# A change to a kernel

A Trainium2 kernel in raw Bass. Each change is traced through the code before it is run; then its result is given, and at the end why.

## The inputs

From the reference program:

~~~python
kernel_name = 'mk_decoder_postln_d1_seqx_r4_838ca9'
~~~

The reference program's inputs, by name, type and shape:

~~~text
x: float32 [2, 512, 1024]
ctx_4096: float32 [2, 1024, 1024]
L0_attn_in_proj_w: float32 [1024, 4096]
L0_attn_conv_w: float32 [2048, 4]
L0_attn_conv_b: float32 [2048]
L0_attn_x_proj_w: float32 [96, 2048]
L0_attn_dt_proj_w: float32 [2048, 64]
L0_attn_dt_bias: float32 [2048]
L0_attn_A_log: float32 [2048, 16]
L0_attn_D_param: float32 [2048]
L0_attn_out_proj_w: float32 [1024, 2048]
L0_attn_dt_ln_w: float32 [64]
L0_attn_B_ln_w: float32 [16]
L0_attn_C_ln_w: float32 [16]
L0_xattn_Wq: float32 [1536, 1024]
L0_xattn_Wk: float32 [384, 1024]
L0_xattn_Wv: float32 [384, 1024]
L0_xattn_Wo: float32 [1024, 1536]
L0_ffn_w1: float32 [3584, 1024]
L0_ffn_w1_scale: float32 [28, 8]
L0_ffn_w3: float32 [3584, 1024]
L0_ffn_w3_scale: float32 [28, 8]
L0_ffn_w2: float32 [1024, 3584]
L0_ffn_w2_scale: float32 [8, 28]
~~~

## The kernel

This version passes the check below. Parts that the changes do not touch are left out, as marked.

~~~python
from contextlib import ExitStack
import numpy as np
import concourse.bass as bass
from concourse import mybir
F32 = mybir.dt.float32
F32R = mybir.dt.float32r
ALU = mybir.AluOpType
ACT = mybir.ActivationFunctionType
AX_X = mybir.AxisListType.X
P = 128
B, L, H = 2, 512, 1024
TOK = B * L
HT = H // P
DIN, NS, R, KC = 2048, 16, 64, 4
IT = DIN // P
E = R + 2 * NS
CTX = 1024
NH, KV, HD = 16, 4, 96
# ... lines 19 to 29 left out
class Phase:
    def __init__(self, nc):
        self.nc, self.banks, self.sems = nc, ExitStack(), []
    def bank(self, name, shape):
        return self.banks.enter_context(self.nc.psum_tensor(name, shape, F32))
    def sem(self, name):
        self.sems.append(self.nc.alloc_semaphore(name))
        return self.sems[-1]
# ... lines 38 to 42 left out
class Arena:
    def __init__(self, nc, phase, at=BASE):
        self.nc, self.phase, self.at = nc, phase, at
    def __call__(self, name, shape, dt=F32):
        size = 4
        for n in shape[1:]:
            size *= n
        size = (size + 31) // 32 * 32
        assert self.at + size <= TOP, (self.phase, name, self.at + size - TOP)
        t = self.nc.alloc_sbuf_tensor_at(f"{self.phase}_{name}", list(shape), dt, offset=self.at)
        self.at += size
        return t
def f32(ap):
    return ap.bitcast(F32)
# ... lines 57 to 60 left out
def mamba_in(nc, res, d, xc):
    sb = Arena(nc, "in")
    def sem(n):
        return res.sem("in_" + n)
# ... lines 65 to 67 left out
    x_lo = Arena(nc, "in")("x_lo", [P, HT, TOK], F32R)
# ... lines 69 to 80 left out
    eps = sb("eps", [E, 1])
    meanw = sb("meanw", [E, E])
    zero = sb("zero", [P, P], F32R)
    over = Arena(nc, "in_over", sb.at)
# ... lines 85 to 91 left out
    assert sb.at <= TOP - 4 * B * IT * L
    ps = [res.bank(f"in_ps{s}", [P, B, L]) for s in range(2)]
    ps_dt = [res.bank(f"in_ps_dt{s}", [P, B, L]) for s in range(2)]
# ... lines 95 to 115 left out
    with nc.Block() as block:
        @block.sync
        def _(sp):
# ... lines 119 to 131 left out
            sp.dma_start(meanw[:], d["mean_w"]).then_inc(par_ld, 16)
# ... lines 133 to 138 left out
            with sp.Fori(0, IT // 2) as j:
# ... lines 140 to 147 left out
            with sp.Fori(IT // 2 + 1, IT - 1) as j:
# ... lines 149 to 172 left out
        def _(act):
            def split_w(s, load):
                act.wait_ge(w_ld[s], load)
                nc.scalar.activation(w_hi[s][:], w[s][:], ACT.Copy).then_inc(w_hi_done, 1)
# ... lines 177 to 183 left out
            act.sem_inc(left, 1)
            split_w(0, 16)
            for k in range(HT):
                act.wait_ge(x_ld[k], 16)
                nc.scalar.activation(x_hi[:, k], x[:, k], ACT.Copy).then_inc(x_hi_done, 1)
            act.wait_ge(init_done, 3)
            with act.Fori(0, IT // 2) as j:
                for s in range(2):
# ... lines 192 to 195 left out
                    nc.scalar.activation(xz[s][:, :, KC - 1:], ps[s][:], ACT.Copy).then_inc(left, 1)
# ... lines 197 to 201 left out
                    nc.scalar.activation(xc_hi[s][:], xc4[:, :, m, :], ACT.Copy).then_inc(xc_hi_done, 1)
# ... lines 203 to 205 left out
            nc.scalar.activation(ssm, ps_xp, ACT.Copy).then_inc(ssm_done, 1)
# ... lines 207 to 210 left out
            nc.scalar.activation(rms, ps_ms, ACT.Sqrt, bias=eps[:, 0:1]).then_inc(rms_done, 1)
# ... lines 212 to 225 left out
            with act.Fori(IT // 2 + 1, IT - 1) as j:
# ... lines 227 to 240 left out
        def _(dve):
            def split_w(s, n):
                dve.wait_ge(w_hi_done, n)
                nc.vector.tensor_tensor(w_lo[s][:], w[s][:], f32(w_hi[s][:]), ALU.subtract).then_inc(w_lo_done, 1)
            for s in range(2):
                nc.vector.memset(xz[s][:, :, 0:KC - 1], 0.0).then_inc(init_done, 1)
            nc.vector.memset(eps[:], RMS_EPS).then_inc(init_done, 1)
# ... lines 248 to 253 left out
            for k in range(HT):
                dve.wait_ge(x_hi_done, k + 1)
                nc.vector.tensor_tensor(x_lo[:, k], x[:, k], f32(x_hi[:, k]), ALU.subtract).then_inc(x_lo_done, 1)
            dve.wait_ge(par_ld, 16 * 8)
            with dve.Fori(0, IT // 2) as j:
                for s in range(2):
# ... lines 260 to 263 left out
                    nc.vector.tensor_tensor(xpw_lo[s][:], xpw[:, m, :], f32(xpw_hi[s][:]),
                                            ALU.subtract).then_inc(xpw_done, 1)
# ... lines 266 to 275 left out
                    nc.vector.tensor_tensor(xc_lo[s][:], xc4[:, :, m, :], f32(xc_hi[s][:]),
                                            ALU.subtract).then_inc(xc_lo_done, 1)
# ... lines 278 to 284 left out
            def softplus(i):
# ... lines 286 to 289 left out
                for s in range(2):
                    dve.wait_ge(one_done, i + s + 1)
                    nc.vector.tensor_tensor(dd[s][:], ee[s][:], dd[s][:], ALU.subtract).then_inc(rest_done, 1)
# ... lines 293 to 299 left out
            with dve.Fori(IT // 2 + 1, IT - 1) as j:
# ... lines 301 to 309 left out
        def _(pool):
            pool.wait_ge(par_ld, 16 * 8)
            pool.wait_ge(zeroed, 5)
            with pool.Fori(0, IT // 2) as j:
# ... lines 314 to 318 left out
        def _(pe):
            def main(m, s):
                pe.wait_ge(w_lo_done, m + 1)
                pe.wait_ge(left, m)
                for k in range(HT):
                    pe.wait_ge(x_lo_done, k + 1)
                    for b in range(B):
                        c = slice(b * L, (b + 1) * L)
# ... lines 327 to 340 left out
            with pe.Fori(0, IT // 2) as j:
# ... lines 342 to 360 left out
            with pe.Fori(IT // 2 + 1, IT) as j:
# ... lines 362 to 365 left out
def mamba_scan(nc, res, d, xc):
    sb = Arena(nc, "scan")
    def sem(n):
        return res.sem("scan_" + n)
# ... lines 370 to 380 left out
    assert KF == SB and NU <= NIT - 2
# ... lines 382 to 397 left out
    assert sb.at <= TOP - 4 * NIT * L
    ps_a = [res.bank(f"scan_ps_a{s}", [P, 2, L]) for s in range(SB)]
    ps_y = res.bank("scan_ps_y", [P, L])
    ps_k = res.bank("scan_ps_k", [P, KC_TOK])
# ... lines 402 to 413 left out
    def blocks(eng, body):
        body(0, 0, None, None)
        with eng.Fori(0, NKC) as j:
            for s in range(SB):
                body(SB * j + s + 1, (s + 1) % SB, j, s)
        with eng.Fori(NKC, (NIT - 2) // SB) as j:
# ... lines 420 to 422 left out
    with nc.Block() as block:
        @block.sync
        def _(sp):
# ... lines 426 to 452 left out
            def blocks_with_keys(first, last):
                with sp.Fori(first, last) as j:
# ... lines 455 to 485 left out
            with sp.Fori(NKC, (NIT - 2) // SB - 1) as j:
# ... lines 487 to 500 left out
        def _(act):
            def diagonal(it, s):
                nc.scalar.activation(d_diag[s][:], ident[:], ACT.Copy, scale=d_p[:, bass.ds(it, 1)]).then_inc(diag_done, 1)
            def store_keys(c, i):
                act.wait_ge(k_mm, KF * c + i + 1)
                act.wait_ge(k_st, 16 * (KF * c + i))
                nc.scalar.activation(kb[:], ps_k[:], ACT.Copy).then_inc(kb_done, 1)
# ... lines 508 to 531 left out
            nc.scalar.activation(a_neg[:], a_exp[:], ACT.Copy, scale=-1.0).then_inc(a_done, 1)
# ... lines 533 to 536 left out
        def _(dve):
# ... lines 538 to 541 left out
            def after(it, s):
# ... lines 543 to 545 left out
                nc.vector.tensor_tensor(yb[s][:], ps_y[:], sz[s][:], ALU.mult).then_inc(epi_done, 1)
            def body(it, s, chunk, tile):
                first = isinstance(it, int) and it == 0
                for k in range(NK):
# ... lines 550 to 558 left out
                    if not (first and k == 0):
                        times_c(n - 1, (slot - 1) % SB, (k - 1) % NK)
                    if k == 2 and not first:
                        after(it - 1, (s - 1) % SB)
            for free, count in ((scanned, 2 * SL), (g_ready, SB)):
                dve.sem_inc(free, count)
# ... lines 565 to 569 left out
        def _(pool):
# ... lines 571 to 587 left out
        def _(pe):
            def body(it, s, chunk, tile):
# ... lines 590 to 599 left out
                nc.tensor.matmul(ps_y[:], d_diag[s][:], xc[:, it], start=True, stop=False)
                for k in range(NK):
                    pe.wait_ge(g_ready, SB + NK * it + k + 1)
                    for h in range(2):
                        last = nc.tensor.matmul(ps_y[:], ident[:], g[(2 * s + k) % SB][:, h], start=False,
# ... lines 605 to 611 left out
            pe.sem_inc(summed, SB + 1)
            pe.wait_ge(par_ld, 16 * 5)
            blocks(pe, body)
class Norm:
    def __init__(self, nc, res, phase, v, mean_w, eps, sq, std, rstd, ps_mean, ps_var, summed=False, shared=0, like=None):
        def sem(n):
            return res.sem(f"{phase}_ln_{n}")
        self.nc, self.v, self.summed = nc, v, summed
        self.mean_w, self.eps = mean_w, eps
        self.sq = sq
        self.std, self.rstd = std, rstd
        self.total, self.sq_total = std, rstd
# ... lines 624 to 634 left out
    def constants(self):
        self.nc.vector.memset(self.mean_w[:], 1.0 / H).then_inc(self.const_set, 1)
        self.nc.vector.memset(self.eps[:, 0:1], LN_EPS).then_inc(self.const_set, 1)
# ... lines 638 to 650 left out
    def mean(self, pe, adds=HT):
        pe.wait_ge(self.const_set, 2)
        pe.wait_ge(self.total_done, adds)
        for b in range(self.parts):
            last = self.nc.tensor.matmul(self.ps_mean[:, b], self.mean_w[:], self.total[:, b], start=True, stop=True)
# ... lines 656 to 663 left out
    def center_tile(self, dve, m):
        dve.wait_ge(self.mean_done, 1)
        self.nc.vector.tensor_tensor(self.tile(m), self.tile(m), self.ps_mean, ALU.subtract).then_inc(self.c_done, 1)
# ... lines 667 to 671 left out
    def variance(self, pe):
        if self.summed:
            pe.wait_ge(self.sq_used, HT)
            for b in range(self.parts):
                last = self.nc.tensor.matmul(self.ps_var[:, b], self.mean_w[:], self.sq_total[:, b], start=True, stop=True)
        else:
            for m in range(HT):
                pe.wait_ge(self.sq_done, m + 1)
                for b in range(self.parts):
                    last = self.nc.tensor.matmul(self.ps_var[:, b], self.mean_w[:], self.sq[m % 2][:, b],
# ... lines 682 to 685 left out
    def table(self, act):
        act.wait_ge(self.const_set, 2)
        self.nc.scalar.activation(self.eps[:, 1:2], self.eps[:, 0:1], ACT.Sqrt).then_inc(self.const_set, 1)
# ... lines 689 to 694 left out
    def root(self, act):
        act.wait_ge(self.var_done, 1)
        self.nc.scalar.activation(self.std[:], self.ps_var, ACT.Sqrt, bias=self.eps[:, 0:1]).then_inc(self.std_done, 1)
    def scale(self, dve):
        dve.wait_ge(self.std_done, 1)
        self.nc.vector.reciprocal(self.rstd[:], self.std[:]).then_inc(self.rstd_done, 1)
# ... lines 701 to 703 left out
        for m in range(self.by_vector):
            self.nc.vector.tensor_tensor(self.tile(m), self.tile(m), self.rstd[:], ALU.mult).then_inc(self.out_done, 1)
    def pool(self, pool):
        pool.wait_ge(self.rstd_done, 1)
        pool.wait_ge(self.c_done, HT)
        for m in range(self.by_vector, HT):
            self.nc.gpsimd.tensor_tensor(self.tile(m), self.tile(m), self.rstd[:], ALU.mult).then_inc(self.out_pool, 1)
# ... lines 711 to 721 left out
def project_norm_qkv(nc, res, d):
    sb = Arena(nc, "mid")
    def sem(n):
        return res.sem("mid_" + n)
    KT = IT
    NSTEP = B * KT
# ... lines 728 to 739 left out
    raw_at = Arena(nc, "mid_raw", sb.at)
    wraw = [raw_at(f"w{s}", [P, HT, KW]) for s in range(2)]
    norm_at = Arena(nc, "mid_norm", sb.at)
# ... lines 743 to 745 left out
    mean_w, eps = sb("mean_w", [P, P]), sb("eps", [P, 2])
    sq = [norm_at(f"sq{s}", [P, B, L]) for s in range(2)]
    std, rstd = norm_at("std", [P, B, L]), norm_at("rstd", [P, B, L])
    h_hi0, h_lo0 = sb("h_hi0", [P, HT, L], F32R), sb("h_lo0", [P, HT, L], F32R)
    second = Arena(nc, "mid_second", sb.at)
# ... lines 751 to 753 left out
    a_hi = [sb(f"a_hi{s}", [P, L], F32R) for s in range(2)]
    a_lo = [sb(f"a_lo{s}", [P, L], F32R) for s in range(2)]
# ... lines 756 to 758 left out
    ps = res.bank("mid_ps", [P, 8, L])
    ps_k, ps_v, ps_q = ps[:, 0:2], ps[:, 2:4], ps[:, 4:8].rearrange("p (s b) l -> p s b l", s=2)
    ln = Norm(nc, res, "mid", v, mean_w, eps, sq, std, rstd, ps[:, 4:6], ps[:, 6:8], summed=True)
    a_ld = [sem(f"a_ld{s}") for s in range(2)]
    w_ld = [sem(f"w_ld{s}") for s in range(2)]
    v_ld, h_ld = sem("v_ld"), sem("h_ld")
# ... lines 765 to 778 left out
    def steps(eng, body, between):
        for i, (first, last) in enumerate(((0, 3), (3, 5), (5, KT // 2 - 1))):
            with eng.Fori(first, last) as j:
# ... lines 782 to 784 left out
        for n in range(KT - 2, KT + 1):
            body(n, n % 2)
        between[3]()
        body(KT + 1, 1)
        with eng.Fori(KT // 2 + 1, NSTEP // 2) as j:
# ... lines 790 to 796 left out
    with nc.Block() as block:
        @block.sync
        def _(sp):
            def load(n, s):
                sp.dma_start(w[s][:], d["w_out"][n % KT]).then_inc(w_ld[s], 16)
                sp.dma_start(a[s][:], d["y"][n]).then_inc(a_ld[s], 16)
            for s in range(2):
                load(s, s)
            def next_steps(first, last):
                with sp.Fori(first, last) as j:
                    for s in range(2):
                        sp.wait_ge(lo_done, 2 * (2 * j + s) + 2)
                        load(2 * j + s + 2, s)
# ... lines 810 to 815 left out
            for m in range(HT):
                if m % 4 == 0:
                    next_steps(5 + m // 4, 6 + m // 4)
                sp.dma_start(v[:, m], d["x_t"][m]).then_inc(v_ld, 16)
# ... lines 820 to 823 left out
            ln.sync(sp, lambda m: d["x1"][m])
# ... lines 825 to 830 left out
            with sp.Fori(0, QF // 2 - 1) as j:
# ... lines 832 to 843 left out
        def _(act):
            def step(n, s):
                act.wait_ge(used, n)
                act.wait_ge(w_ld[s], 16 * (n // 2 + 1))
                nc.scalar.activation(w_hi[s][:], w[s][:], ACT.Copy).then_inc(hi_done, 1)
                act.wait_ge(a_ld[s], 16 * (n // 2 + 1))
                nc.scalar.activation(a_hi[s][:], a[s][:], ACT.Copy).then_inc(hi_done, 1)
            def split_w(b):
                act.wait_ge(wraw_ld[b], 16)
                nc.scalar.activation((wk_hi, wv_hi)[b][:], wraw[b][:], ACT.Copy).then_inc(kv_hi_done, 1)
            def split(q):
# ... lines 855 to 860 left out
                nc.scalar.activation(h_hi[q % 2][:], src, ACT.Copy).then_inc(h_hi_done, 1)
            def place(q):
                return (q // CC, q % CC * L) if q < B * CC else (q - B * CC, CTX)
            def keys(q):
                b, t0 = place(q)
                for i in range(KF):
# ... lines 867 to 870 left out
                    nc.scalar.activation(kb[n % 2][:], ps_k[:, n % 2], ACT.Copy).then_inc(kb_done, 1)
                    act.wait_ge(kb_done, n + 3)
                    act.dma_start(d["k"][b, i * P:(i + 1) * P, t0:t0 + L], kb[n % 2][:]).then_inc(k_st[n % 2], 16)
            def values(q):
                b, t0 = place(q)
                for i in range(VT):
# ... lines 877 to 882 left out
                    nc.scalar.activation(vb[n % 2][:], ps_v[:, n % 2, 0:KW], ACT.Copy).then_inc(vb_done, 1)
# ... lines 884 to 888 left out
            def split_wq(m, s):
                act.wait_ge(wq_ld[s], 16 * (m // 2) + 16)
                nc.scalar.activation(wq_hi[s][:], wq[s][:], ACT.Copy).then_inc(wq_hi_done, 1)
            def query(m, s):
                act.wait_ge(q_mm, m + 1)
                act.wait_ge(q_st[s], 16 * (m // 2))
                nc.scalar.activation(qb[s][:], ps_q[:, s], ACT.Copy).then_inc(qb_done, 1)
            for free in (kb_done, vb_done, qb_done):
                act.sem_inc(free, 2)
# ... lines 898 to 909 left out
            with act.Fori(0, QF // 2 - 1) as j:
# ... lines 911 to 916 left out
        def _(dve):
            def step(n, s):
                dve.wait_ge(hi_done, 2 * n + 1)
                nc.vector.tensor_tensor(w_lo[s][:], w[s][:], f32(w_hi[s][:]), ALU.subtract).then_inc(lo_done, 1)
                dve.wait_ge(hi_done, 2 * n + 2)
                nc.vector.tensor_tensor(a_lo[s][:], a[s][:], f32(a_hi[s][:]), ALU.subtract).then_inc(lo_done, 1)
            def split_w(b):
                dve.wait_ge(kv_hi_done, b + 1)
                nc.vector.tensor_tensor((wk_lo, wv_lo)[b][:], wraw[b][:], f32((wk_hi, wv_hi)[b][:]),
                                        ALU.subtract).then_inc(kv_lo_done, 1)
            def split(q):
                dve.wait_ge(h_hi_done, q + 1)
                src = h[:] if q < B * CC else latent(q)
                nc.vector.tensor_tensor(h_lo[q % 2][:], src, f32(h_hi[q % 2][:]), ALU.subtract).then_inc(h_lo_done, 1)
            def add(b):
                dve.wait_ge(used, KT * (b + 1) + 1)
                dve.wait_ge(v_ld, 16 * HT)
# ... lines 934 to 952 left out
            with dve.Fori(0, QF // 2) as j:
                for s in range(2):
                    dve.wait_ge(wq_hi_done, 2 * j + s + 1)
                    nc.vector.tensor_tensor(wq_lo[s][:], wq[s][:], f32(wq_hi[s][:]), ALU.subtract).then_inc(wq_lo_done, 1)
        @block.tensor
        def _(pe):
            def step(n, s, start=False, stop=False):
                pe.wait_ge(lo_done, 2 * n + 2)
                for m in range(HT):
                    if start and n > 0:
                        pe.wait_ge(v_done, m + 1)
                    c = slice(m * P, (m + 1) * P)
                    last = three_passes(nc, ps[:, m], w_hi[s][:, c], w_lo[s][:, c], a_hi[s][:], a_lo[s][:], start, stop)
                last.then_inc(used, 1)
            def keys(q):
                s = q % 2
                pe.wait_ge(h_lo_done, q + 1)
                for i in range(KF):
                    n = KF * (q - B * CC) + i
                    pe.wait_ge(kb_done, n + 1)
                    c = slice(i * P, (i + 1) * P)
# ... lines 974 to 977 left out
            def values(q, part):
                s = q % 2
                pe.wait_ge(h_lo_done, q + 1)
                for i in part:
                    pe.wait_ge(vb_done, VT * q + i + 1)
                    c = slice(i * P, (i + 1) * P)
# ... lines 984 to 987 left out
            pe.sem_inc(used, 1)
            for b in range(B):
                step(KT * b, 0, start=True)
                step(KT * b + 1, 1)
                with pe.Fori(KT // 2 * b + 1, KT // 2 * (b + 1) - 1) as j:
                    for s in range(2):
                        step(2 * j + s, s)
                step(KT * b + KT - 2, 0)
                step(KT * b + KT - 1, 1, stop=True)
# ... lines 997 to 1011 left out
            with pe.Fori(0, QF // 2) as j:
# ... lines 1013 to 1020 left out
def attention(nc, res, d):
    sb = Arena(nc, "at")
    def sem(n):
        return res.sem("at_" + n)
# ... lines 1025 to 1048 left out
    ps_mx = res.bank("at_ps_mx", [P, NB, L])
    ps_s = [res.bank(f"at_ps_s{s}", [P, L]) for s in range(2)]
    ps_o = [res.bank(f"at_ps_o{s}", [P, L]) for s in range(2)]
    ps_t = res.bank("at_ps_t", [HD + 1, L])
# ... lines 1053 to 1063 left out
    def heads(eng, body):
        with eng.Fori(0, NW // 2) as j:
# ... lines 1066 to 1069 left out
    with nc.Block() as block:
        @block.sync
        def _(sp):
# ... lines 1073 to 1077 left out
            def store(hd, s):
                sp.wait_ge(on_done, 3 * hd + 3)
                sp.dma_start(d["attn"][hd], on[s][:]).then_inc(on_st[s], 16)
# ... lines 1081 to 1101 left out
        def _(act):
            def split_kv(w, s, part):
                act.wait_ge(kv_ld, 32 * (w + 1))
                if part < 3:
                    c = slice(part * L, (part + 1) * L)
                    nc.scalar.activation(k_hi[s][0:HD, c], k[:, c], ACT.Copy).then_inc(kv_hi_done, 1)
                else:
                    c = slice((part - 3) * ST // 3, (part - 2) * ST // 3)
                    nc.scalar.activation(v_hi[s][:, c, 0:HD], v[:, c], ACT.Copy).then_inc(kv_hi_done, 1)
            def queries(hd, s):
                act.wait_ge(q_ld[s % 2], 16 * (hd // 2 + 1))
                nc.scalar.activation(q_hi[s][0:HD], q[s % 2][:], ACT.Copy).then_inc(q_hi_done, 1)
            def row(hd, s):
                act.wait_ge(t_mm, hd + 1)
                nc.scalar.activation(q_hi[s][HD:HD + 1], ps_t[HD:HD + 1], ACT.Copy).then_inc(row_done, 1)
            def body(hd, w, g, s):
                for t in range(ST):
# ... lines 1119 to 1124 left out
                    nc.scalar.activation(p_hi[t % NSL][:], p[t % NSL][:], ACT.Copy).then_inc(p_hi_done, 1)
# ... lines 1126 to 1132 left out
            act.sem_inc(exp_done, 2)
# ... lines 1134 to 1142 left out
        def _(dve):
            def split_kv(w, s):
                dve.wait_ge(kv_hi_done, 6 * w + 6)
                nc.vector.tensor_tensor(k_lo[s][:], k[:], f32(k_hi[s][0:HD]), ALU.subtract).then_inc(kv_lo_done, 1)
                nc.vector.tensor_tensor(v_lo[s][:, :, 0:HD], v[:], f32(v_hi[s][:, :, 0:HD]),
                                        ALU.subtract).then_inc(kv_lo_done, 1)
            def queries(hd, s):
                dve.wait_ge(q_hi_done, hd + 1)
                nc.vector.tensor_tensor(q_lo[s][:], q[s % 2][:], f32(q_hi[s][0:HD]), ALU.subtract).then_inc(q_lo_done, 1)
# ... lines 1152 to 1193 left out
        def _(pool):
            def body(hd, w, g, s):
                for t in range(ST):
# ... lines 1197 to 1199 left out
                    nc.gpsimd.tensor_tensor(p_lo[t % NSL][:], p[t % NSL][:], f32(p_hi[t % NSL][:]),
                                            ALU.subtract).then_inc(p_lo_done, 1)
            pool.sem_inc(p_lo_done, NSL)
            heads(pool, body)
        @block.tensor
        def _(pe):
# ... lines 1206 to 1219 left out
                last.then_inc(t_mm, 1)
            def scores(hd, t, e, s):
                pe.wait_ge(exp_done, ST * hd + t + 1)
                c = slice(t * P, (t + 1) * P)
                nc.tensor.matmul(ps_s[t % 2][:], k_hi[s][:, c], q_hi[e][:], start=True, stop=False)
                nc.tensor.matmul(ps_s[t % 2][:], k_hi[s][0:HD, c], q_lo[e][:], start=False, stop=False)
                nc.tensor.matmul(ps_s[t % 2][:], k_lo[s][:, c], q_hi[e][0:HD], start=False, stop=True).then_inc(s_mm, 1)
            def values(bank, t, s):
                three_passes(nc, ps_o[bank][:], v_hi[s][:, t], v_lo[s][:, t], p_hi[t % NSL][:], p_lo[t % NSL][:],
                             t == 0, t == ST - 1).then_inc(pv_mm, 1)
            def body(hd, w, g, s):
                e = g % 2
                pe.wait_ge(row_done, hd + 1)
                pe.wait_ge(q_lo_done, hd + 1)
                if g == 0:
                    pe.wait_ge(kv_lo_done, 2 * w + 2)
                for t in range(ST):
                    scores(hd, t, g, s)
                    pe.wait_ge(p_lo_done, NSL + ST * hd + t - LAG + 1)
                    if t < LAG:
                        values(1 - e, ST + t - LAG, s if g else 1 - s)
                    else:
                        if t == LAG:
                            pe.wait_ge(on_done, 3 * hd)
                        values(e, t - LAG, s)
                    if t in (0, 2, 5, 7):
                        nw = w + 1 if g == G - 1 else w
                        maximum(hd + 1, nw, (g + 1) % NQ, 1 - s if g == G - 1 else s, (0, 2, 5, 7).index(t))
                    if t == 10:
                        transposes(hd + 1)
            pe.wait_ge(id_ld, 16)
            pe.wait_ge(set_done, SET)
            nc.tensor.matmul(ps_o[1][:], v_hi[1][:, 0], p_hi[NSL - 1][:], start=True, stop=False).then_inc(before_done, 1)
            pe.sem_inc(pv_mm, NSL - LAG)
            for i in range(QT):
                maximum(0, 0, 0, 0, i)
            transposes(0)
            heads(pe, body)
            for t in range(ST - LAG, ST):
                pe.wait_ge(p_lo_done, NSL + ST * (NHD - 1) + t + 1)
                values(1, t, 1)
def attention_out_feed_forward(nc, res, d, attn, out):
    KT = NH * HD // P
    KH = KT // 2
    NLB = 2 * HT
    sb = Arena(nc, "ff")
    def sem(n):
        return res.sem("ff_" + n)
    attn_at = Arena(nc, "ff_attn", sb.at)
    a_hi, a_lo = zip(*((attn_at(f"a_hi{b}", [P, KT, L], F32R), attn_at(f"a_lo{b}", [P, KT, L], F32R)) for b in range(B)))
    x_hi, x_lo = zip(*((sb(f"x_hi{b}", [P, HT, L], F32R), sb(f"x_lo{b}", [P, HT, L], F32R)) for b in range(B)))
    assert HT <= KT
    h_hi, h_lo = sb("h_hi", [P, CF, B, L], F32R), sb("h_lo", [P, CF, B, L], F32R)
    assert attn_at.at <= sb.at
    y = sb("y", [P, HT, TOK])
    wo_at = Arena(nc, "ff_wo", sb.at)
    wo = [wo_at(f"wo{s}", [P, KH, P]) for s in range(2)]
    wo_hi = [wo_at(f"wo_hi{s}", [P, KH, P], F32R) for s in range(2)]
# ... lines 1278 to 1294 stand in the diff
                    rstd[:, one], mean_bank, var_bank, **how)
    ps_o = [ps_y[s][:, 0] for s in range(2)]
    ln_x = [norm("ao0", 0, ps_y[0][:, 1:2], ps_y[1][:, 1:2], summed=True, shared=5)]
# ... lines 1298 to 1306 stand in the diff
    sc_ld = sem("sc_ld")
    w_ld = [sem(f"w_ld{s}") for s in range(4)]
    w2_ld = [sem(f"w2_ld{s}") for s in range(2)]
    x_hi_done, x_lo_done = ([sem(f"x_{part}_done{b}") for b in range(B)] for part in ("hi", "lo"))
    ws_done, w_hi_done, w_lo_done = sem("ws_done"), sem("w_hi_done"), sem("w_lo_done")
    w2s_done, w2_hi_done, w2_lo_done = sem("w2s_done"), sem("w2_hi_done"), sem("w2_lo_done")
    g_mm, u_mm, y_mm = sem("g_mm"), sem("u_mm"), sem("y_mm")
    sg_done, hf_done, h_hi_done, h_lo_done, y_done = (sem("sg_done"), sem("hf_done"), sem("h_hi_done"),
                                                      sem("h_lo_done"), sem("y_done"))
    with nc.Block() as block:
        @block.sync
        def _(sp):
# ... lines 1319 to 1339 stand in the diff
            for n in range(NLB, B * NLB):
                next_wo(n, n % 2)
            sp.wait_ge(wo_used, B * NLB)
            load_w(1, 1)
            for s in range(2):
                sp.dma_start(w2[s][:], d["w_2"][s]).then_inc(w2_ld[s], 16)
            def chunk(c, tiles, pairs):
                for f in range(tiles):
                    sp.wait_ge(w_lo_done, 2 * (CF * c + f) + 2)
                    load_w(CF * c + f + 2, f % 2)
                with sp.Fori(0, pairs) as j:
                    for s in range(2):
                        sp.wait_ge(w2_lo_done, HT * c + 2 * j + s + 1)
                        sp.dma_start(w2[s][:], d["w_2"][HT * c + 2 * j + s + 2]).then_inc(w2_ld[s], 16)
            with sp.Fori(0, FC - 1) as c:
                chunk(c, CF, HT // 2)
            chunk(FC - 1, CF - 2, HT // 2 - 1)
            for b in range(B):
                ln_y[b].sync(sp, lambda m: out[m, :, b * L:(b + 1) * L])
            for b in range(B):
                ln_y[b].wait_stored(sp)
        @block.scalar
        def _(act):
            def split_w(f, e):
                for i in range(2):
                    n = 2 * f + i
                    act.wait_ge(ws_done, n + 1)
                    act.wait_ge((g_mm, u_mm)[i], f)
                    nc.scalar.activation(w_hi[2 * i + e][:], w[2 * i + e][:], ACT.Copy).then_inc(w_hi_done, 1)
            def split_w2(n, s):
                act.wait_ge(w2s_done, n + 1)
                act.wait_ge(y_mm, n)
                nc.scalar.activation(w2_hi[s][:], w2[s][:], ACT.Copy).then_inc(w2_hi_done, 1)
            def split_wo(n, s):
                act.wait_ge(wo_ld[s], 16 * (n // 2 + 1))
                nc.scalar.activation(wo_hi[s][:], wo[s][:], ACT.Copy).then_inc(wo_hi_done, 1)
            def split_x(b):
# ... lines 1377 to 1393 stand in the diff
                split_wo(NLB + n, n % 2)
                if 3 <= n < 3 + HT:
                    ln_x[0].squares(act, [n - 3])
                if n == 3 + HT + 1:
                    ln_x[0].root(act)
            for i in range(2):
                act.wait_ge(ws_done, i + 1)
                nc.scalar.activation(w_hi[2 * i][:], w[2 * i][:], ACT.Copy).then_inc(w_hi_done, 1)
            split_x(0)
            ln_x[1].squares(act, range(HT))
            ln_x[1].root(act)
            split_x(1)
            def chunk(c, last=False):
                for f in range(CF):
                    ff = CF * c + f
                    if f < CF - 1:
                        split_w(ff + 1, 1 - f % 2)
                    else:
                        for s in range(2):
                            split_w2(HT * c + s, s)
                    act.wait_ge(g_mm, ff + 2)
                    act.wait_ge(hf_done, ff)
                    nc.scalar.activation(sg[:], ps_g[:], ACT.Silu).then_inc(sg_done, 1)
                    act.wait_ge(hf_done, ff + 1)
                    act.wait_ge(y_mm, HT * c + 1)
                    nc.scalar.activation(h_hi[:, f], hf[:], ACT.Copy).then_inc(h_hi_done, 1)
                with act.Fori(0, HT // 2 - 1) as j:
                    for s in range(2):
                        split_w2(HT * c + 2 * j + s + 2, s)
                if not last:
                    split_w(CF * c + CF, 0)
            with act.Fori(0, FC - 1) as c:
                chunk(c)
            chunk(FC - 1, last=True)
            ln_y[0].table(act)
            for b in range(B):
                ln_y[b].squares(act, range(HT))
            for b in range(B):
                ln_y[b].root(act)
        @block.vector
        def _(dve):
            def scale_w(f, e):
                for i in range(2):
                    slot = 2 * i + e
                    dve.wait_ge(w_ld[slot], 16 * (f // 2 + 1))
                    sc = scales[i][:, bass.ds(f * HT, HT)].unsqueeze(2).to_broadcast([P, HT, P])
                    nc.vector.tensor_tensor(w[slot][:], w[slot][:], sc, ALU.mult).then_inc(ws_done, 1)
            def rest_w(f, e):
                for i in range(2):
                    slot = 2 * i + e
                    dve.wait_ge(w_hi_done, 2 * f + i + 1)
                    nc.vector.tensor_tensor(w_lo[slot][:], w[slot][:], f32(w_hi[slot][:]),
                                            ALU.subtract).then_inc(w_lo_done, 1)
            def scale_w2(n, s):
                dve.wait_ge(w2_ld[s], 16 * (n // 2 + 1))
                sc = scales[2][:, bass.ds(n * CF, CF)].unsqueeze(2).to_broadcast([P, CF, P])
                nc.vector.tensor_tensor(w2[s][:], w2[s][:], sc, ALU.mult).then_inc(w2s_done, 1)
            def rest_w2(n, s):
                dve.wait_ge(w2_hi_done, n + 1)
                nc.vector.tensor_tensor(w2_lo[s][:], w2[s][:], f32(w2_hi[s][:]), ALU.subtract).then_inc(w2_lo_done, 1)
            def add_y(c, m, s):
                dve.wait_ge(y_mm, HT * c + m + 2)
                c = y[:, m].rearrange("p (b l) -> p b l", b=B)
                nc.vector.tensor_tensor(c, c, ps_y[s], ALU.add).then_inc(y_done, 1)
            def split_wo(n, s):
                dve.wait_ge(wo_hi_done, n + 1)
                nc.vector.tensor_tensor(wo_lo[s][:], wo[s][:], f32(wo_hi[s][:]), ALU.subtract).then_inc(wo_lo_done, 1)
            def add_o(b, m, s):
                dve.wait_ge(wo_used, NLB * b + 2 * m + 2)
                c = ln_x[b].tile(m)
                nc.vector.tensor_tensor(c, c, ps_o[s].unsqueeze(1), ALU.add).then_inc(v_done, 1)
                dve.wait_ge(v_done, HT * b + m + 1)
                ln_x[b].add(dve, m)
            def split_x(b):
                for m in range(HT):
# ... lines 1469 to 1492 stand in the diff
                split_wo(NLB + n, n % 2)
                if 3 <= n < 3 + HT:
                    ln_x[0].center_tile(dve, n - 3)
                if 4 <= n < 4 + HT:
                    ln_x[0].add_square(dve, n - 4)
                if n % 2:
                    add_o(1, n // 2 - 1, 1 - n // 2 % 2)
                if n == 4 + HT:
                    ln_x[0].scale(dve)
            rest_w(0, 0)
            split_x(0)
            add_o(1, HT - 1, 1)
            ln_x[1].center(dve)
            ln_x[1].scale(dve)
            split_x(1)
            def chunk(c, last=False):
                for f in range(CF):
                    ff = CF * c + f
                    if f < CF - 1:
                        scale_w(ff + 1, 1 - f % 2)
                        rest_w(ff + 1, 1 - f % 2)
                    else:
                        for s in range(2):
                            scale_w2(HT * c + s, s)
                            rest_w2(HT * c + s, s)
                    dve.wait_ge(sg_done, ff + 1)
                    dve.wait_ge(u_mm, ff + 2)
                    dve.wait_ge(h_lo_done, ff)
                    nc.vector.tensor_tensor(hf[:], sg[:], ps_u[:], ALU.mult).then_inc(hf_done, 1)
                    dve.wait_ge(h_hi_done, ff + 1)
                    nc.vector.tensor_tensor(h_lo[:, f], hf[:], f32(h_hi[:, f]), ALU.subtract).then_inc(h_lo_done, 1)
                if last:
                    for b in range(B):
                        ln_y[b].setup()
                    for m in range(HT):
                        if m + 2 < HT:
                            scale_w2(HT * c + m + 2, m % 2)
                        add_y(c, m, m % 2)
                        if m + 2 < HT:
                            rest_w2(HT * c + m + 2, m % 2)
                        dve.wait_ge(y_done, HT * c + m + 2)
                        for b in range(B):
                            ln_y[b].add(dve, m)
                    return
                with dve.Fori(0, HT // 2 - 1) as j:
                    for s in range(2):
                        n = HT * c + 2 * j + s
                        scale_w2(n + 2, s)
                        add_y(c, 2 * j + s, s)
                        rest_w2(n + 2, s)
                scale_w(CF * c + CF, 0)
                rest_w(CF * c + CF, 0)
                for s in range(2):
                    add_y(c, HT - 2 + s, s)
            with dve.Fori(0, FC - 1) as c:
                chunk(c)
            chunk(FC - 1, last=True)
            for b in range(B):
                ln_y[b].center(dve)
            for b in range(B):
                ln_y[b].scale(dve)
        @block.gpsimd
        def _(pool):
            for ln in (*ln_x, *ln_y):
                ln.pool(pool)
        @block.tensor
        def _(pe):
            def product_o(b, m, bank, s):
# ... lines 1561 to 1567 stand in the diff
            def product(ps, slot, batches=range(B)):
                for k in range(HT):
                    for b in batches:
                        pe.wait_ge(x_lo_done[b], k + 1)
                        last = three_passes(nc, ps[:, b], w_hi[slot][:, k], w_lo[slot][:, k], x_hi[b][:, k],
                                            x_lo[b][:, k], k == 0, k == HT - 1)
                return last
            def down(c, m, s):
                n = HT * c + m
                pe.wait_ge(w2_lo_done, n + 1)
                pe.wait_ge(y_done, n)
                for k in range(CF):
                    pe.wait_ge(h_lo_done, CF * c + k + 1)
                    for b in range(B):
                        last = three_passes(nc, ps_y[s][:, b], w2_hi[s][:, k], w2_lo[s][:, k], h_hi[:, k, b],
                                            h_lo[:, k, b], k == 0, k == CF - 1)
                last.then_inc(y_mm, 1)
            for free in (g_mm, u_mm, y_mm):
                pe.sem_inc(free, 1)
            def chunk(c, tiles):
                for f in tiles:
                    ff = CF * c + f
                    pe.wait_ge(w_lo_done, 2 * ff + 1)
                    pe.wait_ge(sg_done, ff)
                    product(ps_g, f % 2).then_inc(g_mm, 1)
                    pe.wait_ge(w_lo_done, 2 * ff + 2)
                    pe.wait_ge(hf_done, ff)
                    product(ps_u, 2 + f % 2).then_inc(u_mm, 1)
                with pe.Fori(0, HT // 2) as j:
                    for s in range(2):
                        down(c, 2 * j + s, s)
            for m in range(2):
                for s in range(2):
                    product_o(0, m, m, s)
            with pe.Fori(1, HT // 2) as j:
                for t in range(2):
                    pe.wait_ge(v_done, 2 * j + t - 1)
                    for s in range(2):
                        product_o(0, 2 * j + t, t, s)
            for m in range(HT):
                pe.wait_ge(v_done, HT + m - 1)
                for s in range(2):
                    product_o(1, m, m % 2, s)
                    if (m, s) == (0, 1):
                        ln_x[0].mean(pe)
                    if 2 * m + s == 2 + HT:
                        ln_x[0].variance(pe)
            ln_x[1].mean(pe)
            pe.wait_ge(w_lo_done, 1)
            product(ps_g, 0, [0])
            ln_x[1].variance(pe)
            pe.wait_ge(w_lo_done, 2)
            product(ps_u, 2, [0])
            product(ps_g, 0, [1]).then_inc(g_mm, 1)
            product(ps_u, 2, [1]).then_inc(u_mm, 1)
            chunk(0, range(1, CF))
            with pe.Fori(1, FC) as c:
                chunk(c, range(CF))
            for b in range(B):
# ... lines 1627 to 1629 left out
def decoder_layer(nc, d):
    for name, shape in (("bc", [B, 2 * NS, L]), ("sz", [B * IT, P, L]), ("dt", [B * IT, P, L]), ("y", [B * IT, P, L]), ("x1", [HT, P, TOK]),
                        ("q", [B, NH * HD, L]), ("k", [B, KV * HD, S]), ("v", [B, KV, P, ST, HD]), ("attn", [B * NH + 1, HD, L])):
        d[name] = nc.dram_tensor(name, shape, F32, kind="Internal").ap()
    xc = nc.alloc_sbuf_tensor_at("xc", [P, B * IT, L], F32, offset=TOP - 4 * B * IT * L)
    attn = d["attn"][1:].rearrange("(b h) e l -> b (h e) l", b=B).rearrange("b (i p) l -> i p b l", p=P)
    def phase(f, *args):
        res = Phase(nc)
        f(nc, res, *args)
        res.release()
# ... lines 1640 to 1643 left out
    phase(attention_out_feed_forward, d, attn, d["out"])
def kernel(**inputs):
# ... lines 1646 to 1656 left out
    arrays = {
# ... lines 1658 to 1674 left out
        "w_o": tiles(a[q + "Wo"], HT, NH * HD // P, split=2),
# ... lines 1676 to 1682 left out
        "mean_w": ((group[:, None] == group[None, :]) / np.repeat([R, NS, NS], [R, NS, NS])[:, None]).astype(np.float32),
# ... lines 1684 to 1691 left out
~~~

## The check

Each version is built for the chip and then run in the instruction-level simulator with its race detector on. The run must end, and the outputs must be finite and agree with the reference within bounds. A version can fail by a data race, a semaphore race, a deadlock, NaN or inf, wrong values, a read of memory that it has not written, or a refusal by the build. The simulator fills memory that was never written with NaN and refuses most reads of bytes that still belong to an earlier tile. The race detector takes semaphore waits and drains, with what follows from them, as order. Queue order serves between TensorE's matmuls and transposes, except in the row-tile case below; on another engine it does not order a compute instruction's write after an earlier compute instruction's read, whatever the distance. It also counts as data races, when nothing orders them, two engines on one PSUM bank and 32-partition quadrant, reads included; two matmuls from different row tiles of one tiling mode into one bank and quadrant; and two Pool instructions in which different Q7 cores both read or both write the same 16 partitions, the cores being counted from each operand's start partition. A wait on an engine's compute instruction covers its earlier compute instructions. Most reads of SBUF or PSUM bytes last written under another tensor's name are refused, padding included.

## Change 1, to the kernel above

~~~diff
--- before.py
+++ after.py
@@ -1278,17 +1278,24 @@
     wo_lo = [wo_at(f"wo_lo{s}", [P, KH, P], F32R) for s in range(2)]
     w, w_hi, w_lo = [None] * 4, [None] * 4, [None] * 4
     for s in (1, 3, 0, 2):
+        if s == 0:
+            raw1 = Arena(nc, "ff_raw1", sb.at)("a_raw", [P, KT, L])
         w[s] = sb(f"w{s}", [P, HT, P])
         w_hi[s], w_lo[s] = sb(f"w_hi{s}", [P, HT, P], F32R), sb(f"w_lo{s}", [P, HT, P], F32R)
         assert s != 3 or wo_at.at <= sb.at
+    raw_at = sb.at
     w2 = [sb(f"w2_{s}", [P, CF, P]) for s in range(2)]
     w2_hi = [sb(f"w2_hi{s}", [P, CF, P], F32R) for s in range(2)]
     w2_lo = [sb(f"w2_lo{s}", [P, CF, P], F32R) for s in range(2)]
     sg = sb("sg", [P, B, L])
     hf = sb("hf", [P, B, L])
+    ps_y = [res.bank(f"ff_ps_y{s}", [P, B, L])[:] for s in range(2)]
+    std, rstd = sb("std", [P, B, L]), sb("rstd", [P, B, L])
+    raw0 = Arena(nc, "ff_raw0", raw_at)("a_raw", [P, KT, L])
+    assert raw_at + 4 * KT * L <= sb.at and KT * L <= 2 * 3 * HT * P
+    a_raw = (raw0, raw1)
     scales = [sb(f"scale{n}", [P, FT * HT]) for n in range(3)]
-    ps_y = [res.bank(f"ff_ps_y{s}", [P, B, L])[:] for s in range(2)]
-    mean_w, eps, std, rstd = sb("mean_w", [P, P]), sb("eps", [P, 2]), sb("std", [P, B, L]), sb("rstd", [P, B, L])
+    mean_w, eps = sb("mean_w", [P, P]), sb("eps", [P, 2])
     def norm(name, b, mean_bank, var_bank, **how):
         one = slice(b, b + 1)
         return Norm(nc, res, name, y[:, :, b * L:(b + 1) * L], mean_w, eps, [sg[:, one], hf[:, one]], std[:, one],
@@ -1298,9 +1305,9 @@
     ln_x.append(norm("ao1", 1, ps_y[0][:, 0:1], ps_y[1][:, 0:1], shared=3, like=ln_x[0]))
     ln_y = [norm(f"ff{b}", b, ps_y[0][:, b:b + 1], ps_y[1][:, b:b + 1], shared=3, like=ln_x[0]) for b in range(B)]
     ps_g, ps_u = res.bank("ff_ps_g", [P, B, L]), res.bank("ff_ps_u", [P, B, L])
-    a_ld = [sem(f"a_ld{s}") for s in range(2)]
+    a_ld = [[sem(f"a_ld{b}_{i}") for i in range(KT // 2)] for b in range(B)]
     wo_ld = [sem(f"wo_ld{s}") for s in range(2)]
-    v_ld = sem("v_ld")
+    v_ld = [sem(f"v_ld{i}") for i in range(2)]
     a_hi_done, a_lo_done = sem("a_hi_done"), sem("a_lo_done")
     wo_hi_done, wo_lo_done, wo_used = sem("wo_hi_done"), sem("wo_lo_done"), sem("wo_used")
     v_done = sem("v_done")
@@ -1319,21 +1326,32 @@
             def load_w(f, e):
                 for i, name in enumerate(("w_1", "w_3")):
                     sp.dma_start(w[2 * i + e][:], d[name][f]).then_inc(w_ld[2 * i + e], 16)
-            for s in range(2):
-                sp.dma_start(wo[s][:], d["w_o"][s]).then_inc(wo_ld[s], 16)
-            for b in range(B):
-                with sp.Fori(0, KT // 2) as j:
-                    for s in range(2):
-                        sp.wait_ge(a_lo_done, KT * b + 2 * j)
-                        sp.dma_start((sg, hf)[s][:, 0], attn[2 * j + s][:, b]).then_inc(a_ld[s], 16)
-            for m in range(HT):
-                sp.dma_start(y[:, m], d["x1"][m]).then_inc(v_ld, 16)
+            def load_a(b, pair):
+                c = slice(2 * pair, 2 * pair + 2)
+                sp.dma_start(a_raw[b][:, c], attn[c, :, b].rearrange("i p l -> p i l")).then_inc(a_ld[b][pair], 16)
+            def load_v(i):
+                c = slice(HT // 2 * i, HT // 2 * (i + 1))
+                sp.dma_start(y[:, c], d["x1"][c].rearrange("m p t -> p m t")).then_inc(v_ld[i], 16)
+            sp.dma_start(wo[0][:], d["w_o"][0]).then_inc(wo_ld[0], 16)
+            for i in range(KT // 2):
+                load_a(0, i)
+            sp.dma_start(wo[1][:], d["w_o"][1]).then_inc(wo_ld[1], 16)
+            load_v(0)
             def next_wo(n, s):
                 sp.wait_ge(wo_lo_done, n - 1)
                 sp.dma_start(wo[s][:], d["w_o"][n % NLB]).then_inc(wo_ld[s], 16)
-            with sp.Fori(1, NLB // 2) as j:
-                for s in range(2):
-                    next_wo(2 * j + s, s)
+            def next_pairs(first, last):
+                with sp.Fori(first, last) as j:
+                    for s in range(2):
+                        next_wo(2 * j + s, s)
+            next_pairs(1, 2)
+            load_v(1)
+            for i in range(3):
+                next_pairs(i + 2, i + 3)
+                load_a(1, 2 * i)
+                load_a(1, 2 * i + 1)
+            next_pairs(5, NLB // 2)
+            sp.wait_ge(a_lo_done, KT)
             for n, name in enumerate(("s_1", "s_3", "s_2")):
                 sp.dma_start(scales[n][:], d[name].partition_broadcast(P)).then_inc(sc_ld, 16)
             load_w(0, 0)
@@ -1377,17 +1395,21 @@
                 for m in range(HT):
                     ln_x[b].wait_tile(act, m)
                     nc.scalar.activation(x_hi[b][:, m], y[:, m, b * L:(b + 1) * L], ACT.Copy).then_inc(x_hi_done[b], 1)
-            for s in range(2):
-                split_wo(s, s)
-            for b in range(B):
-                with act.Fori(0, KT // 2) as j:
+            def split_a(b, pair):
+                c = slice(2 * pair, 2 * pair + 2)
+                act.wait_ge(a_ld[b][pair], 16)
+                nc.scalar.activation(a_hi[b][:, c], a_raw[b][:, c], ACT.Copy).then_inc(a_hi_done, 1)
+            split_wo(0, 0)
+            for i in range(KT // 2):
+                split_a(0, i)
+            split_wo(1, 1)
+            for i, (first, last) in enumerate(((0, 4), (4, 6), (6, 8))):
+                with act.Fori(first, last) as j:
                     for s in range(2):
-                        act.wait_ge(a_ld[s], 16 * (KT // 2 * b + j + 1))
-                        nc.scalar.activation(a_hi[b][:, 2 * j + s], (sg, hf)[s][:, 0], ACT.Copy).then_inc(a_hi_done, 1)
-            with act.Fori(0, NLB // 2) as j:
-                for s in range(2):
-                    act.wait_ge(wo_used, 2 * j + s + 1)
-                    split_wo(2 * j + s + 2, s)
+                        act.wait_ge(wo_used, 2 * j + s + 1)
+                        split_wo(2 * j + s + 2, s)
+                split_a(1, 2 * i)
+                split_a(1, 2 * i + 1)
             ln_x[0].table(act)
             for n in range(2, NLB):
                 act.wait_ge(wo_used, NLB + n - 1)
@@ -1469,24 +1491,29 @@
                     dve.wait_ge(x_hi_done[b], m + 1)
                     nc.vector.tensor_tensor(x_lo[b][:, m], y[:, m, b * L:(b + 1) * L], f32(x_hi[b][:, m]),
                                             ALU.subtract).then_inc(x_lo_done[b], 1)
+            def split_a(b, pair):
+                c = slice(2 * pair, 2 * pair + 2)
+                dve.wait_ge(a_hi_done, KT // 2 * b + pair + 1)
+                nc.vector.tensor_tensor(a_lo[b][:, c], a_raw[b][:, c], f32(a_hi[b][:, c]), ALU.subtract).then_inc(a_lo_done, 1)
             ln_x[0].constants()
+            dve.sem_inc(y_done, 1)
+            split_wo(0, 0)
+            for i in range(KT // 2):
+                split_a(0, i)
+            split_wo(1, 1)
+            dve.wait_ge(a_lo_done, KT // 2)
             for b in range(B):
                 ln_x[b].setup()
-            dve.sem_inc(y_done, 1)
-            for s in range(2):
-                split_wo(s, s)
-            for b in range(B):
-                with dve.Fori(0, KT // 2) as j:
-                    for s in range(2):
-                        dve.wait_ge(a_hi_done, KT * b + 2 * j + s + 1)
-                        nc.vector.tensor_tensor(a_lo[b][:, 2 * j + s], (sg, hf)[s][:, 0], f32(a_hi[b][:, 2 * j + s]),
-                                                ALU.subtract).then_inc(a_lo_done, 1)
-            dve.wait_ge(v_ld, 16 * HT)
-            with dve.Fori(0, HT // 2) as j:
-                for t in range(2):
-                    for s in range(2):
-                        split_wo(4 * j + 2 * t + s + 2, s)
-                    add_o(0, 2 * j + t, t)
+            for i, (first, last) in enumerate(((0, 2), (2, 3), (3, 4))):
+                if i < 2:
+                    dve.wait_ge(v_ld[i], 16)
+                with dve.Fori(first, last) as j:
+                    for t in range(2):
+                        for s in range(2):
+                            split_wo(4 * j + 2 * t + s + 2, s)
+                        add_o(0, 2 * j + t, t)
+                split_a(1, 2 * i)
+                split_a(1, 2 * i + 1)
             dve.wait_ge(sc_ld, 48)
             scale_w(0, 0)
             for n in range(2, NLB):
@@ -1561,7 +1588,7 @@
                 pe.wait_ge(wo_lo_done, NLB * b + 2 * m + s + 1)
                 for k in range(KH):
                     kk = s * KH + k
-                    pe.wait_ge(a_lo_done, KT * b + kk + 1)
+                    pe.wait_ge(a_lo_done, KT // 2 * b + kk // 2 + 1)
                     last = three_passes(nc, ps_o[bank], wo_hi[s][:, k], wo_lo[s][:, k], a_hi[b][:, kk], a_lo[b][:, kk],
                                         kk == 0, kk == KT - 1)
                 last.then_inc(wo_used, 1)
~~~

### Trace

1. Hunks in order.
   - Allocation: `raw1` is placed at `sb.at` before slot 0 and `raw0` at `raw_at`; `std`/`rstd` move ahead of the scales; `ps_y` moves.
   - Semaphores: `a_ld` becomes 2×6 single-use semaphores, and `v_ld` becomes two.
   - SP: one pair of attention tiles per DMA, two `x1` loads, `next_pairs` pieces, and a new `sp.wait_ge(a_lo_done, KT)`.
   - ACT: `split_a` per pair, with the `wo` loop cut into (0,4), (4,6), (6,8).
   - DVE: `split_a` per pair, `setup` later, with the loop cut into (0,2), (2,3), (3,4).
   - PE: the `a_lo_done` threshold is now `KT // 2 * b + kk // 2 + 1`.

2. Constants. `KT = NH * HD // P` = 16·96/128 = 12, KH = 6, HT = 8, NLB = 16, L = 512. One `a_raw` takes 12·512·4 = 24576 bytes per partition.

3. Does `raw1` hit live bytes? It starts after slots 1 and 3, and `assert s != 3 or wo_at.at <= sb.at` keeps the `wo` buffers below it. Slots 0 and 2 hold 2·3·8·128·4 = 24576 bytes, exactly the size of `raw1`, so the second half of the new assertion holds with equality. The first tensor written over these bytes is `w[0]`/`w[2]`, by `load_w(0, 0)`, which follows `sp.wait_ge(a_lo_done, KT)`. That wait covers the DVE reads and, through `a_hi_done`, the ACT reads. The overlay itself is safe.

4. Does `raw0` hit live bytes? It spans `w2*`, `sg`, `hf` and perhaps `std`/`rstd`. The size of CF stands in left-out lines. Six w2 tensors take 6·CF·512 bytes and the four others 16384, so the assertion needs CF of at least 3. `setup` touches `std`/`rstd` only after `dve.wait_ge(a_lo_done, KT // 2)`, which is 6, the count after all batch-0 splits. `mean_w` and `eps`, set by `constants()` before that, are allocated beyond the asserted end of `raw0`. No overlap is live.

5. New DMA operands. `attn` is [i, p, b, l]. `attn[c, :, b]` is [2, 128, 512], rearranged to [128, 2, 512], the shape of `a_raw[b][:, c]`. `d["x1"][c]` is [4, 128, 1024], rearranged to [128, 4, 1024], the shape of `y[:, c]`. The SBUF side takes its partitions from dim 0, and the last dim is contiguous. The Trainium skill's DMA page warns that two DMAs in flight on one semaphore can fill each other's count. Here each `a_ld` and `v_ld` semaphore carries one DMA, and waiting for 16 means that all of it has landed.

6. PE threshold. Each `split_a` adds one and covers two tiles. For b=0, kk=11 the wait is 6; for b=1, kk=0 it is 7, and kk=11 gives 12. DVE `split_a(1, 0)` waits for `a_hi_done` ≥ 7, which matches ACT's count of one per pair. The units agree.

7. First trips. SP issues wo 0, six a pairs, wo 1, half of y; then `next_pairs(1, 2)` issues n=2 (wait `wo_lo_done` ≥ 1) and n=3 (wait ≥ 2).
   - ACT does wo split 0, six a splits, wo split 1.
   - DVE does the same, so `a_lo_done` = 6 and `wo_lo_done` = 2.
   - PE runs products 0 and 1, so `wo_used` = 2.
   - ACT's j=0 splits wo 2 and 3, DVE follows, then `add_o(0, 0)` finds `wo_used` ≥ 2.
   
   No circular wait shows here.

8. Middle trip. DVE piece (0,2) does wo splits 2..9 and adds 0..3. ACT piece (0,4) does wo splits 2..9, waiting for `wo_used` 1..8. SP has issued n=4..9 between the batch-1 loads. PE m=3 waits for `v_done` ≥ 2, already met after add 1. Both engines then do `split_a(1, 0)` and `(1, 1)`, giving `a_lo_done` = 8. The next pieces do wo splits 10..13, adds 4 and 5, and pairs 2 and 3, so `a_lo_done` = 10. SP's `next_pairs(5, NLB // 2)` covers j=5,6,7, that is n=10..15, with waits of 9..14 on `wo_lo_done`. All close.

9. Last trip of the ACT pieces: (6, 8) has j=6 → wo splits 14, 15 and j=7 → `split_wo(2 * j + s + 2, s)` with n=16 and 17. `split_wo(16, 0)` waits `act.wait_ge(wo_ld[s], 16 * (n // 2 + 1))`, which is 144. Loads on `wo_ld[0]` up to n=14 are n=0,2,…,14: eight loads, 128. Who issues n=16? Only `for n in range(NLB, B * NLB): next_wo(n, n % 2)`, which comes after `sp.wait_ge(a_lo_done, KT)` in SP's order.

10. Can `a_lo_done` reach 12 before that? Its only increments are in DVE's `split_a`. After pair (1, 3) it stands at 6+4 = 10. The last two, `split_a(1, 4)` and `split_a(1, 5)`, stand after DVE's piece (3, 4). With j=3 that piece runs `split_wo(4 * j + 2 * t + s + 2, s)` for n=14, 15, then 16, 17. DVE's `split_wo(16, 0)` waits for `wo_hi_done` ≥ 17, which needs ACT's split 16. ACT is also held at that split before its own `split_a(1, 4)`.

11. The cycle is therefore closed. SP waits for `a_lo_done` 12 and holds 10; DVE waits for `wo_hi_done` 17 and holds 16; ACT waits for `wo_ld[0]` 144 and holds 128, and the missing load lies behind SP's wait. PE cannot break it: after product 15 it has no increment on these semaphores, and its batch-1 product n=16 needs `wo_lo_done` ≥ 17. Was a second route open in the earlier code? There SP reached n=16 without a wait on the last a splits; the removed per-tile `a_lo_done` waits came ahead of the `wo` loops. The added wait is what closes the cycle.

12. Could anything else stop the run sooner? The y halves are waited on by `v_ld[i]` before their adds 0..3 and 4..7. Each reuse of `wo[s]` waits for `wo_lo_done` ≥ n-1, the DVE split of n-2, which follows ACT's read through `wo_hi_done`. `wo_hi` is guarded by `wo_used`. No race appears before the stall. Eleven more semaphores is a small growth.

13. Weighing: the overlays, shapes and counts hold, and one fault is certain on every schedule. In batch 0's last trip, SP, ACT and DVE should wait on each other for ever. The forecast is a deadlock; a build refusal over the unseen CF or space is the only earlier alternative, and an unlikely one.

Verdict before the run: it deadlocks (chance of passing: 2 in 100).

### Result

The version deadlocked.

~~~text
DeadlockException: Deadlock detected!
simulate(): machine quiescent with 9 timeline(s) still parked — deadlock:
  Core 0: DVE waits for ACT, ACT waits for SP, SP waits for DVE.
  The program has branches, so an instruction said to be still to come may never run.
  Core 0: DVE is stuck at I-11823 (TensorTensor, kernel.py:1482): ff_wo_hi_done (Sem159) is 16 and must be >= 17. ACT I-11290 (Activation, kernel.py:1393) adds 1 on each pass of its loop, and ACT is stuck in that loop at I-11290; 15 more instructions would add to it.
  Core 0: ACT is stuck at I-11290 (Activation, kernel.py:1393): ff_wo_ld0 (Sem153) is 128 and must be >= 144. SP I-10982 (DMACopy, kernel.py:1342) would add 16, but comes 5 instructions after I-10976, where SP is stuck; 7 more instructions would add to it.
  Core 0: SP is stuck at I-10976 (DMACopy, kernel.py:1356): ff_a_lo_done (Sem158) is 10 and must be >= 12. DVE I-11835 (TensorTensor, kernel.py:1497) would add 1, but comes 7 instructions after I-11823, where DVE is stuck; 1 more instruction would add to it.
  Core 0: PL is stuck at I-12511 (EventSemaphore, just before kernel.py:710): ao0_ln_rstd_done (Sem101) is 0 and must be >= 1. DVE I-11935 (Reciprocal, kernel.py:700) would add 1, but comes 61 instructions after I-11823, where DVE is stuck.
  Core 0: PE is stuc
~~~

## Trying a fix

Steps 9 to 11 found this fault: `ff_a_lo_done` stands at 10 of 12, `ff_wo_hi_done` at 16 of 17, `ff_wo_ld0` at 128 of 144. Loads 16 and 17 must precede SP's wait. Load 20 may not, as it needs DVE's split 18, which follows `scale_w(0, 0)`.

~~~diff
--- before.py
+++ after.py
@@ -1352,9 +1352,11 @@
                 load_a(1, 2 * i + 1)
             next_pairs(5, NLB // 2)
+            for n in range(NLB, NLB + 2):
+                next_wo(n, n % 2)
             sp.wait_ge(a_lo_done, KT)
             for n, name in enumerate(("s_1", "s_3", "s_2")):
                 sp.dma_start(scales[n][:], d[name].partition_broadcast(P)).then_inc(sc_ld, 16)
             load_w(0, 0)
-            for n in range(NLB, B * NLB):
+            for n in range(NLB + 2, B * NLB):
                 next_wo(n, n % 2)
             sp.wait_ge(wo_used, B * NLB)
~~~

Loads 16 and 17 wait only for `wo_lo_done` 15 and 16, which DVE reaches before its split 16. ACT and DVE then finish the piece and the last two `split_a` calls, so the count reaches 12 before `load_w(0, 0)` overwrites `raw1`. Load 18 still follows split 16. Each load is issued once. The main risk is a fault in the later use of the overlaid bytes, which the stall hid; the left-out `Norm` lines bear on it. Chance of passing: 86 in 100.

The patched version passed the check.

The run confirms that loads 16 and 17, issued before the wait, end the stall, and that the overlays pass the detector; the patched version was not run on a chip. The patch cures the fault and keeps the whole change. It gives up only the earlier place of the scale loads and `load_w(0, 0)`, now behind two more loads. Another place to mend is the last trip: ACT and DVE could do `split_a(1, 4)` and `split_a(1, 5)` before split 16 (not run).

## Why change 1 failed

The rule comes from the code and the message: a wait whose increment stands behind itself never ends. In the earlier SP code the a loads waited on at most `KT * b + 2 * j` = 22 of 24, and every a split on ACT and DVE came before the `wo` loops. A chip would hang too (not run); the Trainium skill's page on hangs names an unsatisfiable set of semaphore waits as a cause.

The trace in hindsight. Steps 9 to 11 decided it and hold. The recount also confirms step 6's 7 and 12, step 8's loads 10 to 15 and step 12's eleven added semaphores. Step 4 rested on the unprinted value of CF and on the unprinted body of `setup`. That the program reached the simulator settles step 4's assertion and the build alternative in step 13. The patched version's pass settles the open doubts about the overlays, as far as the simulator goes.

To carry over. When loads are moved or a buffer-reuse wait is added to an in-order issue queue, list every later load behind that wait, and check that none of them is needed, directly or through another engine, before the increments awaited are made, above all where a loop runs ahead into the next batch.
